# A change to a kernel

A Trainium2 kernel in Tile for eight cores. Each change is traced through the code before it is run; then its result is given, and at the end why.

## The inputs

From the reference program:

~~~python
kernel_name = 'mk_flamingo_gated_d1_seqx_r4_c3582e'
~~~

The reference program's inputs, by name, type and shape, before any split over the cores:

~~~text
x: bfloat16 [16, 256, 512]
ctx_1024: bfloat16 [16, 256, 256]
fside_BxSx2_0: bfloat16 [16, 256, 2]
g_xattn: bfloat16 [1]
g_ffn: bfloat16 [1]
L0_xattn_Wq: bfloat16 [512, 512]
L0_xattn_Wkv: bfloat16 [256, 1024]
L0_xattn_Wout: bfloat16 [512, 512]
L0_xattn_bout: bfloat16 [512]
L0_ffn_gate_w: bfloat16 [512, 8]
L0_ffn_up_w: bfloat16 [512, 2048]
L0_ffn_down_w: bfloat16 [2048, 512]
L0_ffn_expert_weight: bfloat16 [512, 512]
L0_ffn_ln_gamma: bfloat16 [512]
L0_ffn_ln_beta: bfloat16 [512]
~~~

## The kernel

This version passes the check below.

~~~python
import numpy as np
import ml_dtypes
import concourse.bass as bass
from concourse import mybir
from contextlib import ExitStack
BF = mybir.dt.bfloat16
F32 = mybir.dt.float32
I32 = mybir.dt.int32
ACT = mybir.ActivationFunctionType
OP = mybir.AluOpType
ENG = mybir.EngineType
AX = mybir.AxisListType
NB = 2
NTOK = 256
EPS = 1e-5
MAGIC = 12582912.0
LO, HI = 2.0 ** -64, 2.0 ** 64
def input_shard_spec():
    m = ("core_a", "core_b", "hbm")
    return {
        "x": (m, None, None),
        "ctx_1024": (m, None, None),
        "fside_BxSx2_0": (m, None, None),
    }
def _consts():
    freq = 10000.0 ** (-np.arange(4) / 4.0) / (2 * np.pi)
    r = np.arange(16)
    turns = freq[(r % 8) // 2]
    d = np.arange(128)
    even = ((d // 16) % 2 == 0).astype(np.float32)
    w = np.zeros((128, 35), np.float32)
    w[:, 0:16] = turns * np.where(r % 2 == 0, -1.0, 1.0)
    w[:, 16:32] = turns
    w[:, 32] = even
    w[:, 33] = 1 - even
    w[:, 34] = 1.0
    ident = np.eye(128).astype(ml_dtypes.bfloat16)
    return np.concatenate([ident, w.view(ml_dtypes.bfloat16)], 1)
def kernel(tc, ins, outs):
    nc = tc.nc
    out = outs[0]
    cdata = _consts()
    cdram = nc.inline_tensor(cdata, name="consts_d")
    NCOL = cdata.shape[1]
    groups = [list(range(8))]
    with ExitStack() as st:
        P1 = st.enter_context(tc.tile_pool(name="one", bufs=1))
        PW = st.enter_context(tc.tile_pool(name="work", bufs=2))
        PP = st.enter_context(tc.tile_pool(name="probs", bufs=4))
        PS_L = st.enter_context(tc.tile_pool(name="psl", bufs=2, space=bass.MemoryType.PSUM))
        PS_M = st.enter_context(tc.tile_pool(name="psm", bufs=3, space=bass.MemoryType.PSUM))
        PS_1 = st.enter_context(tc.tile_pool(name="ps1", bufs=1, space=bass.MemoryType.PSUM))
        cst = P1.tile([128, NCOL], BF, name="cst")
        x = [P1.tile([128, 2, 512], BF, name=f"x{b}") for b in range(NB)]
        cx = [P1.tile([128, 2, 256], BF, name=f"cx{b}") for b in range(NB)]
        pos = P1.tile([128, NB * 2, 2], BF, name="pos")
        wq = [P1.tile([128, 4, 256], BF, name=f"wq{i}") for i in range(2)]
        wk = [P1.tile([128, 2, 256], BF, name=f"wk{i}") for i in range(2)]
        wv = P1.tile([128, 2, 512], BF, name="wv")
        wo = P1.tile([128, 4, 512], BF, name="wo")
        we = P1.tile([128, 4, 512], BF, name="we")
        wg = P1.tile([128, 4, 8], BF, name="wg")
        wu = [P1.tile([128, 4, 1024], BF, name=f"wu{i}") for i in range(2)]
        wd = [P1.tile([128, 8, 512], BF, name=f"wd{i}") for i in range(2)]
        gx = P1.tile([128, 1], BF, name="gx")
        gf = P1.tile([128, 1], BF, name="gf")
        bo = P1.tile([128, 512], BF, name="bo")
        gam = P1.tile([128, 512], BF, name="gam")
        bet = P1.tile([128, 512], BF, name="bet")
        def bc(ap):
            return ap.unsqueeze(0).to_broadcast([128] + list(ap.shape))
        def rows(ap):
            return ap.rearrange("(k p) n -> p k n", p=128)
        ld = nc.sync.dma_start
        kvv = rows(ins["L0_xattn_Wkv"])
        qv = rows(ins["L0_xattn_Wq"])
        x0v = rows(ins["x"][0])
        ld(out=x[0][:, 0], in_=x0v[:, 0])
        nc.scalar.dma_start(out=cst[:], in_=cdram[:, :])
        ld(out=x[0][:, 1], in_=x0v[:, 1])
        nc.scalar.dma_start(out=pos[:], in_=ins["fside_BxSx2_0"].rearrange("b (t p) d -> p (b t) d", p=128))
        ld(out=cx[0][:], in_=rows(ins["ctx_1024"][0]))
        ld(out=wk[0][:], in_=kvv[:, :, 0:256])
        ld(out=wq[0][:], in_=qv[:, :, 0:256])
        ld(out=wk[1][:], in_=kvv[:, :, 256:512])
        ld(out=wv[:], in_=kvv[:, :, 512:1024])
        ld(out=wq[1][:], in_=qv[:, :, 256:512])
        ld(out=x[1][:], in_=rows(ins["x"][1]))
        ld(out=cx[1][:], in_=rows(ins["ctx_1024"][1]))
        ld(out=gx[:], in_=bc(ins["g_xattn"][:]))
        ld(out=gf[:], in_=bc(ins["g_ffn"][:]))
        ld(out=bo[:], in_=bc(ins["L0_xattn_bout"][:]))
        ld(out=wo[:], in_=rows(ins["L0_xattn_Wout"]))
        upv = rows(ins["L0_ffn_up_w"])
        dnv = rows(ins["L0_ffn_down_w"])
        for i in range(2):
            ld(out=wu[i][:], in_=upv[:, :, i * 1024:(i + 1) * 1024])
        ld(out=wg[:], in_=rows(ins["L0_ffn_gate_w"]))
        ld(out=we[:], in_=rows(ins["L0_ffn_expert_weight"]))
        ld(out=gam[:], in_=bc(ins["L0_ffn_ln_gamma"][:]))
        ld(out=bet[:], in_=bc(ins["L0_ffn_ln_beta"][:]))
        for i in range(2):
            ld(out=wd[i][:], in_=dnv[:, 8 * i:8 * i + 8])
        ident = cst[:, 0:128]
        cf = cst[:, 128:NCOL].bitcast(F32)
        maskf = cf[:, 32:34]
        onesf = cf[:, 34:35]
        Va = P1.tile([128, NB, 2, 32, 17], BF, name="Va")
        tabs = P1.tile([128, NB, 2, NTOK], BF, name="tabs")
        xnT = P1.tile([128, NB, 4, NTOK], BF, name="xnT")
        cT = P1.tile([128, NB, 2, NTOK], BF, name="cT")
        KQ = P1.tile([128, NB, 8, NTOK], BF, name="KQ")
        KM = P1.tile([128, NB, 4, NTOK], BF, name="KM")
        xsT = P1.tile([128, 4, NTOK], BF, name="xsT")
        warm = P1.tile([128, 256], BF, name="warm")
        aT = P1.tile([128, NB, 4, NTOK], BF, name="aT")
        x2 = P1.tile([128, NB, 2, 512], F32, name="x2")
        xnT2 = P1.tile([128, NB, 4, NTOK], BF, name="xnT2")
        ysend = P1.tile([128, NB, 2, 512], BF, name="ysend")
        hT = P1.tile([128, 16, NTOK], BF, name="hT")
        recv = [[P1.tile([128, 8, 512], BF, name=f"recv{b}{t}") for t in range(2)] for b in range(NB)]
        tgx = P1.tile([128, 1], F32, name="tgx")
        tgf = P1.tile([128, 1], F32, name="tgf")
        gamt = P1.tile([128, 512], BF, name="gamt")
        bett = P1.tile([128, 512], F32, name="bett")
        bot = P1.tile([128, 512], F32, name="bot")
        Rall = P1.tile([128, NB, 4, 2, 8], F32, name="Rall")
        mhalf = P1.tile([128, 8], F32, name="mhalf")
        junk = P1.tile([128, 8], F32, name="junk")
        vcopy = nc.vector.tensor_copy
        SHUF = [i ^ 1 for i in range(32)]
        def acopy(o, i):
            nc.scalar.activation(o, i, ACT.Copy)
        def mmtile(shape, dt, name):
            return PS_M.tile(shape, dt, name=name, tag="mm")
        def stats(src):
            s_ = PW.tile([128, 6], F32, name="st", tag="st", bufs=4)
            mv = PW.tile([128, 2], F32, name="mv", tag="mv", bufs=6)
            nc.vector.bn_stats(s_[:], src)
            nc.vector.bn_aggr(mv[:], s_[:])
            ve = PW.tile([128, 1], F32, name="ve", tag="ve", bufs=4)
            rs = PW.tile([128, 1], F32, name="rs", tag="rs", bufs=6)
            nc.gpsimd.tensor_scalar(ve[:], mv[:, 1:2], EPS, None, OP.add)
            nc.gpsimd.tensor_tensor(rs[:], ve[:], mhalf[:, 0:1], OP.pow)
            return mv, rs
        fr = {}
        def x_stats(b, t):
            fr[b, t] = stats(x[b][:, t, :])
        def x_norm(b, t):
            mv, rs = fr[b, t]
            xn = PW.tile([128, 512], BF, name="xn", bufs=3)
            nc.vector.tensor_scalar(xn[:], x[b][:, t, :], mv[:, 0:1], rs[:, 0:1], OP.subtract, OP.mult)
            fr[b, t] = xn
        def transposes(dst, src, n, cp):
            tp_ = mmtile([128, n, 128], BF, "tp_")
            for k in range(n):
                nc.tensor.transpose(tp_[:, k, :], src[:, k * 128:(k + 1) * 128], ident)
            cp(dst, tp_[:])
        def x_front(b, t):
            transposes(xnT[:, b, :, t * 128:(t + 1) * 128], fr[b, t], 4, vcopy)
        def ctx_front(b):
            tp_ = mmtile([128, 2, NTOK], BF, "tpc")
            for t in range(2):
                for k in range(2):
                    nc.tensor.transpose(tp_[:, k, t * 128:(t + 1) * 128], cx[b][:, t, k * 128:(k + 1) * 128], ident)
            acopy(cT[:, b], tp_[:])
        turns = P1.tile([128, 2 * NB, 2, 16], F32, name="turns")
        trig = P1.tile([128, 2 * NB, 2, 8, 16], BF, name="trig")
        def angles1():
            n = 2 * NB
            for f in range(2):
                nc.vector.tensor_tensor(
                    turns[:, :, f, :].rearrange("p n (a e) -> p n a e", a=2),
                    pos[:].unsqueeze(3).to_broadcast([128, n, 2, 8]),
                    cf[:, 16 * f:16 * f + 16].rearrange("p (a e) -> p a e", a=2).unsqueeze(1).to_broadcast([128, n, 2, 8]),
                    OP.mult)
            nc.vector.tensor_scalar(turns[:, :, 1, :], turns[:, :, 1, :], 0.25, None, OP.add)
        def angles2():
            rn = PW.tile([128, 2 * NB, 2, 16], F32, name="rn", tag="rn", bufs=1)
            nc.vector.tensor_scalar(rn[:], turns[:], MAGIC, MAGIC, OP.add, OP.subtract)
            nc.vector.tensor_tensor(turns[:], turns[:], rn[:], OP.subtract)
        def angles3(b):
            n = slice(2 * b, 2 * b + 2)
            nc.scalar.activation(trig[:, n].rearrange("p n f h c -> p (n f) h c"),
                                 turns[:, n].rearrange("p n f c -> p (n f) c").unsqueeze(2).to_broadcast([128, 4, 8, 16]),
                                 ACT.Sin, scale=6.2831845)
        def tables(b):
            tp = mmtile([128, 2, NTOK], F32, "tp")
            for f in range(2):
                for t in range(2):
                    nc.tensor.matmul(tp[:, f, t * 128:(t + 1) * 128],
                                     trig[:, 2 * b + t, f].rearrange("p h c -> p (h c)"),
                                     ident, start=True, stop=True)
            acopy(tabs[:, b], tp[:])
        def proj(b, *slots, pool_add=False, pool_mask=True):
            n = len(slots)
            pr = mmtile([128, n, NTOK], F32, "pr")
            for i, sl in enumerate(slots):
                o, t = sl // 4, sl % 4
                w, rhs, nk = ((wk, cT, 2), (wq, xnT, 4))[o]
                for k in range(nk):
                    nc.tensor.matmul(pr[:, i, :], w[t // 2][:, k, (t % 2) * 128:(t % 2 + 1) * 128], rhs[:, b, k, :],
                                     start=(k == 0), stop=(k == nk - 1))
            raw = PW.tile([128, n, NTOK], BF, name="raw", tag="raw")
            acopy(raw[:], pr[:])
            sh = PW.tile([128, n, NTOK], BF, name="sh", tag="sh")
            nc.vector.stream_shuffle(sh[:], raw[:], SHUF)
            def tab(i):
                return tabs[:, b, i, :].unsqueeze(1).to_broadcast([128, n, NTOK])
            nc.vector.tensor_tensor(raw[:], raw[:], tab(1), OP.mult)
            nc.vector.tensor_tensor(sh[:], sh[:], tab(0), OP.mult)
            step = slots[1] - slots[0] if n == 2 else 1
            add = nc.gpsimd if pool_add else nc.vector
            add.tensor_tensor(KQ[:, b, slots[0]:slots[-1] + 1:step, :], raw[:], sh[:], OP.add)
            for sl in slots:
                if sl < 4:
                    eng = nc.gpsimd if pool_mask else nc.vector
                    eng.tensor_scalar(KM[:, b, sl, :], KQ[:, b, sl, :], maskf[:, 1:2], None, OP.mult)
        def v_proj(b, kt):
            pv = mmtile([128, 512], F32, "pv")
            for k in range(2):
                nc.tensor.matmul(pv[:], cT[:, b, k, kt * 128:(kt + 1) * 128], wv[:, k, :], start=(k == 0), stop=(k == 1))
            acopy(Va[:, b, kt, :, 0:16], pv[:].rearrange("p (h c) -> p h c", c=16))
        U_ps = {}
        an_ = {}
        def scores(b, t, e):
            lg = [PS_L.tile([128, 2, 2, NTOK], F32, name="lg", tag="lg") for _ in range(2)]
            for kt in range(2):
                for j in range(4):
                    r = slice(32 * j, 32 * j + 16 + 16 * e)
                    ks = slice(kt * 128, (kt + 1) * 128)
                    keys = KM[r, b, t, ks] if e else KQ[r, b, t, ks]
                    nc.tensor.matmul(lg[j // 2][:, j % 2, kt, :], keys, KQ[r, b, 4 + t, :], start=True, stop=True,
                                     tile_position=(32 * j, 0))
            prs = []
            for jp in range(2):
                pr = PP.tile([128, 2, 2, NTOK], BF, name="pr_", tag="P")
                nc.scalar.activation(pr[:], lg[jp][:], ACT.Exp, scale=0.25)
                prs.append(pr)
            return prs
        def weigh(b, t, e, prs):
            if e == 0:
                U_ps[b, t] = PS_1.tile([128, 2, 8, 17], F32, name="U", tag="U")
            U = U_ps[b, t]
            for j in range(4):
                hh = 2 * j + e
                for qt in range(2):
                    for kt in range(2):
                        nc.tensor.matmul(U[:, qt, hh, :], prs[j // 2][:, j % 2, kt, qt * 128:(qt + 1) * 128],
                                         Va[:, b, kt, 8 * t + hh, :], start=(kt == 0), stop=(kt == 1),
                                         skip_group_check=True)
            if e == 1:
                R = Rall[:, b, t]
                nc.vector.reciprocal(R, U[:, :, :, 16])
                an = PW.tile([128, 2, 8, 16], BF, name="an")
                nc.vector.tensor_tensor(an[:], U[:, :, :, 0:16], R.unsqueeze(3).to_broadcast([128, 2, 8, 16]), OP.mult)
                an_[b, t] = an
        def attn_T(b, t):
            tp_ = mmtile([128, NTOK], BF, "tpa")
            for qt in range(2):
                nc.tensor.transpose(tp_[:, qt * 128:(qt + 1) * 128], an_[b, t][:, qt].rearrange("p h c -> p (h c)"), ident)
            vcopy(aT[:, b, t, :], tp_[:])
        flags = {}
        def flag(b):
            Rb = Rall[:, b].rearrange("p t q h -> p (t q h)")
            c = PW.tile([128, 64], F32, name="gc", bufs=1)
            nc.vector.tensor_scalar(c[:], Rb, LO, HI, OP.max, OP.min)
            bad = PW.tile([128, 64], F32, name="gbad", bufs=1)
            bs = PW.tile([128, 1], F32, name="gbs")
            nc.vector.scalar_tensor_tensor(bad[:], c[:], 1.0, Rb, OP.mult, OP.not_equal, accum_out=bs[:])
            flags[b] = bs
        def flag2(b):
            pf = mmtile([1, 1], F32, "pf")
            nc.tensor.matmul(pf[:], flags[b][:], onesf, start=True, stop=True)
            fl = PW.tile([1, 1], I32, name="gfl")
            vcopy(fl[:], pf[:])
            flags[b] = fl
        def guard(b):
            rv = nc.values_load(flags[b][0:1, 0:1], engines=(ENG.PE, ENG.Activation, ENG.DVE, ENG.Pool, ENG.SP),
                                min_val=0, max_val=8192)
            with tc.If(rv > 0):
                with tc.For_i(0, 4, 1) as t:
                    qf = PW.tile([128, NTOK], BF, name="qf", bufs=1)
                    vcopy(qf[:], KQ[:, b, bass.ds(t + 4, 1), :].rearrange("p o n -> p (o n)"))
                    kf = PW.tile([128, 2, NTOK], BF, name="kf", bufs=1)
                    vcopy(kf[:, 0], KQ[:, b, bass.ds(t, 1), :].rearrange("p o n -> p (o n)"))
                    vcopy(kf[:, 1], KM[:, b, bass.ds(t, 1), :].rearrange("p o n -> p (o n)"))
                    vf = PW.tile([128, 2, 8, 17], BF, name="vf", bufs=1)
                    vcopy(vf[:], Va[:, b, :, bass.ds(t * 8, 8), :])
                    bank = mmtile([128, 512], F32, "bank")
                    U = bank[:, 0:136].rearrange("p (h c) -> p h c", c=17)
                    ps = bank[:, 136:392]
                    pt = ps[:, 0:128].bitcast(BF)
                    for qt in range(2):
                        qs = slice(qt * 128, qt * 128 + 128)
                        for hh in range(8):
                            j, e = hh // 2, hh % 2
                            r = slice(32 * j, 32 * j + 16 + 16 * e)
                            nc.tensor.matmul(ps, qf[r, qs], kf[r, e, :], start=True, stop=True,
                                             tile_position=(32 * j, 0), skip_group_check=True)
                            mx = PW.tile([128, 1], F32, name="fmx")
                            nc.vector.tensor_reduce(mx[:], ps, AX.X, OP.max)
                            nm = PW.tile([128, 1], F32, name="fnm")
                            nc.vector.tensor_scalar(nm[:], mx[:], -0.25, None, OP.mult)
                            pr = PW.tile([128, NTOK], BF, name="fpr")
                            nc.scalar.activation(pr[:], ps, ACT.Exp, bias=nm[:], scale=0.25)
                            for kt in range(2):
                                nc.tensor.transpose(pt[:, kt * 128:kt * 128 + 128], pr[:, kt * 128:kt * 128 + 128], ident)
                            ptc = PW.tile([128, 2, 128], BF, name="fptc")
                            vcopy(ptc[:].rearrange("p k n -> p (k n)"), pt)
                            for kt in range(2):
                                nc.tensor.matmul(U[:, hh, :], ptc[:, kt, :], vf[:, kt, hh, :],
                                                 start=(kt == 0), stop=(kt == 1), skip_group_check=True)
                        R = PW.tile([128, 8], F32, name="fR")
                        nc.vector.reciprocal(R[:], U[:, :, 16])
                        an = PW.tile([128, 8, 16], BF, name="fan")
                        nc.vector.tensor_tensor(an[:], U[:, :, 0:16], R[:].unsqueeze(2).to_broadcast([128, 8, 16]), OP.mult)
                        nc.tensor.transpose(pt[:, 0:128], an[:].rearrange("p h c -> p (h c)"), ident)
                        vcopy(aT[:, b, bass.ds(t, 1), qs].rearrange("p o n -> p (o n)"), pt[:, 0:128])
        def out_proj(b, t):
            po = mmtile([128, 512], F32, "po")
            for k in range(4):
                nc.tensor.matmul(po[:], aT[:, b, k, t * 128:(t + 1) * 128], wo[:, k, :], start=(k == 0), stop=(k == 3))
            nc.vector.scalar_tensor_tensor(x2[:, b, t, :], po[:], tgx[:, 0:1], x2[:, b, t, :], OP.mult, OP.add)
            fr[b, t] = stats(x2[:, b, t, :])
        def norm2(b, t):
            mv, rs = fr[b, t]
            xn = PW.tile([128, 512], BF, name="xn2", bufs=4)
            nc.vector.tensor_scalar(xn[:], x2[:, b, t, :], mv[:, 0:1], rs[:, 0:1], OP.subtract, OP.mult)
            fr[b, t] = xn
        def mid(b, t):
            transposes(xnT2[:, b, :, t * 128:(t + 1) * 128], fr[b, t], 4, vcopy)
            nc.gpsimd.tensor_tensor(x2[:, b, t, :], x2[:, b, t, :], bett[:], OP.add)
        pd_ = {}
        xs_ = {}
        def gate(b, t):
            tk = slice(t * 128, (t + 1) * 128)
            pg = mmtile([128, 8], F32, "pg")
            for k in range(4):
                nc.tensor.matmul(pg[:], xnT2[:, b, k, tk], wg[:, k, :], start=(k == 0), stop=(k == 3))
            m8 = PW.tile([128, 8], F32, name="m8")
            nc.vector.max(m8[:], pg[:])
            s2 = PW.tile([128, 1], F32, name="s2")
            nc.vector.tensor_tensor(s2[:], m8[:, 0:1], m8[:, 1:2], OP.add)
            xs = PW.tile([128, 512], BF, name="xs")
            nc.scalar.activation(xs[:], fr[b, t][:], ACT.Copy, scale=s2[:, 0:1])
            xs_[b, t] = xs
        def gated(b, t):
            transposes(xsT[:, :, t * 128:(t + 1) * 128], xs_[b, t], 4, acopy)
        def up(b, m2, on_act):
            ph = mmtile([128, 2, NTOK], F32, "ph")
            for mm in range(2):
                m = 2 * m2 + mm
                for k in range(4):
                    nc.tensor.matmul(ph[:, mm, :], wu[m // 8][:, k, (m % 8) * 128:(m % 8 + 1) * 128], xnT2[:, b, k, :],
                                     start=(k == 0), stop=(k == 3))
            r = PW.tile([128, 2, NTOK], BF, name="r")
            if on_act:
                nc.scalar.activation(r[:], ph[:], ACT.Relu)
            else:
                nc.vector.tensor_scalar(r[:], ph[:], 0.0, None, OP.max)
            nc.vector.tensor_tensor(hT[:, 2 * m2:2 * m2 + 2, :], r[:], r[:], OP.mult)
        def down(b, t, part):
            tk = slice(t * 128, (t + 1) * 128)
            if part == 0:
                pd_[b, t] = mmtile([128, 512], F32, "pd")
            pd = pd_[b, t]
            for k in range(8 * part, 8 * part + 8):
                nc.tensor.matmul(pd[:], hT[:, k, tk], wd[k // 8][:, k % 8, :], start=(k == 0), stop=False)
            if part == 1:
                for k in range(4):
                    nc.tensor.matmul(pd[:], xsT[:, k, tk], we[:, k, :], start=False, stop=(k == 3))
        def last(b, t):
            pd = pd_[b, t]
            mv, rs = stats(pd[:])
            y = PW.tile([128, 512], F32, name="y", tag="fy")
            nc.vector.scalar_tensor_tensor(y[:], pd[:], mv[:, 0:1], gamt[:], OP.subtract, OP.mult)
            nc.vector.scalar_tensor_tensor(ysend[:, b, t, :], y[:], rs[:, 0:1], x2[:, b, t, :], OP.mult, OP.add)
        def send(cc, b, t):
            rv = recv[b][t]
            s_ = cc.sems[2 * b + t]
            inc = cc.remote_dma_broadcast_einops(rv[:], ysend[:, b, t, :], remote_sem=s_, repeat="R p f -> S p R f")
            cc.wait_inc(s_, inc, acquire=[rv[:]])
            ov = out.rearrange("(r b) (t p) d -> b t p r d", b=NB, p=128)
            nc.sync.dma_start(out=ov[b, t], in_=rv[:])
        L = lambda f, *a: (lambda: f(*a))
        def prep(i):
            if i == 0:
                nc.scalar.activation(tgx[:], gx[:], ACT.Tanh)
                nc.scalar.activation(tgf[:], gf[:], ACT.Tanh)
                nc.gpsimd.tensor_scalar(bot[:], bo[:], tgx[:, 0:1], None, OP.mult)
            elif i == 1:
                nc.gpsimd.tensor_scalar(gamt[:], gam[:], tgf[:, 0:1], None, OP.mult)
                nc.gpsimd.tensor_scalar(bett[:], bet[:], tgf[:, 0:1], None, OP.mult)
            else:
                b = i - 2
                for t in range(2):
                    nc.gpsimd.tensor_tensor(x2[:, b, t, :], x[b][:, t, :], bot[:], OP.add)
        def attention(b, fill):
            prev = None
            for s in range(8):
                t, e = s // 2, s % 2
                prs = scores(b, t, e)
                if prev is not None:
                    weigh(b, *prev)
                if s >= 3 and e == 1:
                    attn_T(b, t - 1)
                for f in fill[s]:
                    f()
                prev = (t, e, prs)
            weigh(b, *prev)
        def warmup(n):
            wm = mmtile([128, 256], F32, "wm")
            for _ in range(n):
                nc.tensor.matmul(wm[:], warm[:, 0:128], warm[:], start=True, stop=True)
        with tc.manual_schedule(engines={ENG.PE, ENG.DVE, ENG.Activation, ENG.Pool}):
            nc.vector.memset(warm[:], 0.0)
            nc.gpsimd.memset(mhalf[:], -0.5)
            nc.gpsimd.memset(junk[:], 1.0)
            nc.gpsimd.tensor_tensor(junk[:, 0:1], junk[:, 0:1], mhalf[:, 0:1], OP.pow)
            nc.gpsimd.memset(Va[:, :, :, :, 16:17], 1.0)
            nc.scalar.activation(junk[:, 1:2], mhalf[:, 0:1], ACT.Sin)
            warmup(14)
            x_stats(0, 0)
            x_stats(0, 1)
            ctx_front(0)
            angles1()
            x_norm(0, 0)
            angles2()
            angles3(0)
            x_norm(0, 1)
            x_front(0, 0)
            tables(0)
            x_front(0, 1)
            proj(0, 0, pool_mask=False)
            angles3(1)
            proj(0, 4)
            proj(0, 1, 2)
            fill0 = [
                [L(v_proj, 0, 0), L(v_proj, 0, 1), L(proj, 0, 3, 5)],
                [L(proj, 0, 6, 7), L(x_stats, 1, 0), L(ctx_front, 1)],
                [L(x_stats, 1, 1), L(prep, 0), L(tables, 1), L(x_norm, 1, 0)],
                [L(x_norm, 1, 1), L(x_front, 1, 0), L(x_front, 1, 1)],
                [L(v_proj, 1, 0), L(proj, 1, 0, 4), L(prep, 2)],
                [L(v_proj, 1, 1), L(proj, 1, 1, 2)],
                [L(proj, 1, 3, 5)],
                [L(prep, 1)],
            ]
            attention(0, fill0)
            fill1 = [
                [L(flag, 0), L(proj, 1, 6, 7), L(attn_T, 0, 3), L(flag2, 0)],
                [L(guard, 0), L(out_proj, 0, 0), L(out_proj, 0, 1), L(prep, 3)],
                [L(norm2, 0, 0), L(norm2, 0, 1), L(mid, 0, 0), L(mid, 0, 1)],
                [L(up, 0, 0, 1), L(up, 0, 1, 0)],
                [L(up, 0, 2, 1), L(up, 0, 3, 0)],
                [L(up, 0, 4, 1), L(up, 0, 5, 0)],
                [L(gate, 0, 0), L(up, 0, 6, 1), L(gate, 0, 1)],
                [L(up, 0, 7, 0), L(gated, 0, 0), L(gated, 0, 1)],
            ]
            attention(1, fill1)
            flag(1)
            down(0, 0, 0)
            attn_T(1, 3)
            flag2(1)
            down(0, 0, 1)
            guard(1)
            with tc.collective(replica_groups=groups, shared_outs=[recv[b][t][:] for b in range(NB) for t in range(2)],
                               sems=4) as cc:
                out_proj(1, 0)
                out_proj(1, 1)
                down(0, 1, 0)
                norm2(1, 0)
                norm2(1, 1)
                last(0, 0)
                down(0, 1, 1)
                mid(1, 0)
                mid(1, 1)
                last(0, 1)
                send(cc, 0, 0)
                for m2 in range(4):
                    up(1, m2, 1)
                send(cc, 0, 1)
                gate(1, 0)
                gate(1, 1)
                for m2 in range(4, 6):
                    up(1, m2, 1)
                gated(1, 0)
                gated(1, 1)
                for m2 in range(6, 8):
                    up(1, m2, 1)
                down(1, 0, 0)
                down(1, 0, 1)
                last(1, 0)
                send(cc, 1, 0)
                down(1, 1, 0)
                down(1, 1, 1)
                last(1, 1)
                send(cc, 1, 1)
~~~

## The check

Each version is built for the chip and then run in the instruction-level simulator with its race detector on. The run must end, and the outputs must be finite and agree with the reference within bounds. A version can fail by a data race, a semaphore race, a deadlock, NaN or inf, wrong values, a read of memory that it has not written, or a refusal by the build. The simulator fills memory that was never written with NaN and refuses most reads of bytes that still belong to an earlier tile. Tile gives a tile its slot at its first write; tiles of one tag take their slots in the order in which the code first writes them, while other ready work may be reordered; a deadlock over slots is found when the kernel is built.

## Change 1, to the kernel above

~~~diff
--- before.py
+++ after.py
@@ -3,6 +3,8 @@
 import concourse.bass as bass
 from concourse import mybir
 from contextlib import ExitStack
+from concourse.kernels.custom_comms.operand import get_peer_info
+from concourse.libnrt import PhysicalAddress, logical_to_physical_core_id
 BF = mybir.dt.bfloat16
 F32 = mybir.dt.float32
 I32 = mybir.dt.int32
@@ -379,10 +381,21 @@
         def send(cc, b, t):
             rv = recv[b][t]
             s_ = cc.sems[2 * b + t]
-            inc = cc.remote_dma_broadcast_einops(rv[:], ysend[:, b, t, :], remote_sem=s_, repeat="R p f -> S p R f")
-            cc.wait_inc(s_, inc, acquire=[rv[:]])
-            ov = out.rearrange("(r b) (t p) d -> b t p r d", b=NB, p=128)
-            nc.sync.dma_start(out=ov[b, t], in_=rv[:])
+            ov = out.rearrange("(r b) (t p) d -> b t p r d", b=NB, p=128)[b, t]
+            for arm in tc.SwitchCoreId([ENG.Pool, ENG.SP]):
+                rank = arm.logical % 8
+                if rank:
+                    node = arm.node_id_4
+                    home = PhysicalAddress.from_phys(logical_to_physical_core_id(arm.logical - rank, node), node_id=node)
+                    peer = get_peer_info(arm.pa, home)
+                    cc.remote_dma(rv[:, rank], ysend[:, b, t, :], remote_sem=s_, pid=home.pnc, routing_id=home.rid,
+                                  dma_engine_mask=peer.peer_dma_mask)
+                else:
+                    if (b, t) == (0, 0):
+                        cc.wait_entry_barrier(synchronizes=[rv[:]])
+                    cc.wait_inc(s_, 7 * 16, acquire=[rv[:]])
+                    nc.sync.dma_start(out=ov[:, 0], in_=ysend[:, b, t, :])
+                    nc.sync.dma_start(out=ov[:, 1:], in_=rv[:, 1:])
         L = lambda f, *a: (lambda: f(*a))
         def prep(i):
             if i == 0:
~~~

### Trace

1. Hunks in order.
 - Hunk 1 imports `get_peer_info`, `PhysicalAddress` and `logical_to_physical_core_id`. It touches no memory.
 - Hunk 2 rewrites the body of `send`. The broadcast of `ysend[:, b, t, :]` into slot R of `recv[b][t]` on all eight cores goes. A switch on the core id over `[ENG.Pool, ENG.SP]` replaces it. Seven arms send to rank 0, and one arm waits, then stores.
 - Buffers are `recv[b][t]` [128, 8, 512] BF, `ysend` [128, 2, 2, 512] BF, `out` and `cc.sems[0..3]`. No tile, pool tag or PSUM bank is added.

2. The names. `rank = arm.logical % 8`, and the replica group is `list(range(8))`, so ranks 0 to 7 match group positions. Rank 0 skips the branch through `if rank:`. For logical 3, `arm.logical - rank` is 0; for logical 7 it is 0. All seven senders therefore name the same home. `get_peer_info(arm.pa, home)` supplies a DMA mask, and `home.pnc` and `home.rid` address the destination. The signatures and bodies of these helpers are not printed; nothing shown contradicts the way they are called.

3. Shapes of the send. `rv[:, rank]` is [128, 512] BF and `ysend[:, b, t, :]` is [128, 512] BF, 1024 bytes per partition on both sides. Rank 1 writes bytes 1024 to 2047 of each partition of the home's tile, rank 4 writes 4096 to 5119, and rank 7 writes 7168 to 8191. No two senders overlap, and slot 0 has no writer. Partitions come from dim 0 on both sides, so the access patterns are of the legal kind.

4. Shapes of the store. `ov` is now the view indexed at `[b, t]`, with dims p, r, d = [128, 8, 512]. `ov[:, 0]` is [128, 512] against `ysend[:, b, t, :]`, and `ov[:, 1:]` is [128, 7, 512] against `rv[:, 1:]`. Row index r selects `(r b)`, so rank 3 with b = 1 lands in batch row 7, as the removed broadcast had it with `R p f -> S p R f`. Does any read touch the never-written slot 0? The only read is `rv[:, 1:]`; the `acquire=[rv[:]]` names the whole tile but is an ordering declaration, not a load. Slot 0 is safe.

5. Semaphore count. Calls are (0,0) on `sems[0]`, (0,1) on `sems[1]`, (1,0) on `sems[2]` and (1,1) on `sems[3]`. Each is used once, so no round shares a count with another. On the home, seven transfers of 16 give 112, and the wait is `7 * 16` = 112. The Trainium skill's DMA page warns that an intermediate value tells nothing about which bytes have landed, while the full count does. Here 112 is the full total of all seven, so an early engine of rank 7 cannot stand in for a late engine of rank 2. The engine mask could be a worry: fewer engines might post fewer than 16. That page says that a DMA's semaphore takes 16 whatever the number of engines; whether the remote form under a mask keeps this is inside `cc.remote_dma`, which is not printed.

6. Senders and semaphores. On ranks 1 to 7 nothing increments their own `s_`, and no wait on it remains for them, because `cc.wait_inc` sits only in the `else` arm. There is no orphaned wait and so no hang from the removed broadcast.

7. Entry barrier. A remote write into the home's `recv` must not precede the home's entry into the collective. The broadcast formerly carried any such handling. The home no longer sends, so it would never meet the barrier by sending; the line `cc.wait_entry_barrier(synchronizes=[rv[:]])` at (0,0) covers that. It names only `recv[0][0]`, though the other three tiles are also remote targets. Is there an earlier local access to them? `recv` tiles have one slot each under unique names in `P1`, and no line before `send` writes or reads them. There is nothing local for the other three to be ordered after. On the sender side, whether `cc.remote_dma` waits for the ready signal lies in unseen code.

8. Source ordering. `ysend[:, b, t, :]` is written once by the DVE line in `last(b, t)` and read by the remote DMA or by the home's SP store. Each `send` follows its `last` in the code, so Tile records the dependence. Each of the four slices is written once, so no later write overtakes a pending read.

9. Deadlock. The home's (0,0) arm waits for 112 on an engine out of Pool and SP. Suppose Pool stalls there. Later Pool work is the `ve` and `rs` lines of `stats` in `last(1, 0)` and `last(1, 1)`. On ranks 1 to 7, `send(cc, 0, 0)` depends on `last(0, 0)`, which needs only local work and the entry signal. The home's entry signal belongs to the collective's start, before its wait. So senders reach (0,0) without anything from the home's later code. The same holds for (0,1), (1,0) and (1,1); senders never wait for home data. No cycle closes.

10. Switch neighbours. The guard's `tc.If` blocks stand before the collective, so no arm nests in them. The arms contain DMA and waits only, no PE, DVE or ACT instruction, in line with the listed engines. `manual_schedule` covers Pool, which keeps program order: `mid(1, 1)` additions and the `last(0, 1)` statistics precede `send(cc, 0, 0)`. SP has only its loads before. No crossbar transpose is present, so the hang condition with remote writes is not met.

11. Output coverage. The old code stored the gathered rows on every core; now only rank 0 does. Is `out` checked on each core, which would leave ranks 1 to 7 with unwritten memory? The printed code gives a shard spec for inputs only. The output's shape covers all eight ranks, and the deciding harness line is left out. Home's two stores cover r = 0 and r = 1 to 7 for all four (b, t), which is the complete result once.

12. Weighing. Counts, shapes, row order and waits agree. The remaining risks are the unseen output collection, which could turn unwritten copies into NaN, and the unseen sender-side barrier. The riskiest new access is the home's read of `rv[:, 1:]`; `cc.wait_inc(s_, 7 * 16, acquire=[rv[:]])` closes it. The forecast is that the version should pass, with moderate confidence.

Verdict before the run: it passes the check (chance of passing: 60 in 100).

### Result

The version deadlocked.

~~~text
concourse.bass_interp.DeadlockException: Deadlock detected!
 Core 0 deadlocked waiting for Sem101 (collective_0_88), sem=80 is_ge 112 in instruction I-17755
 Core 0 deadlocked waiting for Sem97 (barrier_Pool_Activation_PE_DVE_SP_release), sem=0 is_ge 1 in instruction I-17516
~~~

## Trying a fix

Core 0's first line says that Sem101, a collective slot, stands at 80 while 112 is required; its second line, the barrier at 0 of 1, follows from that wait. No core from 1 to 7 is listed, so their sends likely ended and 80 is the whole total. The change announces `7 * 16`, but each send carries `dma_engine_mask=peer.peer_dma_mask`. Step 5 raised that doubt and left it open. Likely a masked send posts one increment per engine: 16 from each of three near peers and 8 from each of four far ones, 48 + 32 = 80. The repair must announce what the senders post. The same line serves all four slots, whose sends have equal masks and shapes. Changing the count keeps the routes that the masks choose.

~~~diff
--- before.py
+++ after.py
@@ -394,5 +394,5 @@
                     if (b, t) == (0, 0):
                         cc.wait_entry_barrier(synchronizes=[rv[:]])
-                    cc.wait_inc(s_, 7 * 16, acquire=[rv[:]])
+                    cc.wait_inc(s_, 3 * 16 + 4 * 8, acquire=[rv[:]])
                     nc.sync.dma_start(out=ov[:, 0], in_=ysend[:, b, t, :])
                     nc.sync.dma_start(out=ov[:, 1:], in_=rv[:, 1:])
~~~

With 80 announced, the count that the message shows satisfies the wait, and because 80 is the whole total, no send can be missing from it. The split into 16 and 8 is inferred. If two sends of 16 went astray instead, their slots would stay unwritten and the store would read unwritten memory. The entry barrier or the output collection may also hide a second fault. The arithmetic fits seven senders well, so a pass is more likely than not. Chance of passing: 72 in 100.

The patched version passed the check.

The run confirms that 80 suffices on all four slots and that the outputs agree; this version was not run on a chip. It cures the fault in the simulator without more order and gives up nothing of the change. It does not test the split into 16 and 8, which guesses at unprinted masks. "No send can be missing from it" did not follow from the message; the right outputs now bear it out.

## Why change 1 failed

The deciding rule comes from the message and the code: a wait must ask for no more than its senders add. Before the change the count came from the call itself: `inc = cc.remote_dma_broadcast_einops(...)`, then `cc.wait_inc(s_, inc, ...)`, so the wait could not differ from what the transfer announced.

`cc.wait_inc` holds no engine by default. The dependent read of `rv[:, 1:]` waits for the count, and announced counts are also waited for at the kernel's end; which of these `I-17755` is, the message does not say.

On a chip, an unmet wait hangs. What a masked remote transfer adds there is not settled by the simulator's run, so the chip's total stays open, and the constant is fixed to this layout.

The trace in hindsight. Step 5 went wrong. It asked the right question, "fewer engines might post fewer than 16", then leaned on the 16 of the Trainium skill's DMA page, which describes SWDGE and HWDGE completions. It left the masked remote form to unseen code, and step 12 turned it into "Counts, shapes, row order and waits agree".

The printed code gave two signs: the mask argument itself, and the removed `inc`, a returned count replaced by a hand-written constant. Step 9 built its argument on 112 being reachable, and pictured the wait stalling Pool, though `cc.wait_inc` by default executes nothing.

Step 10's "SP has only its loads before" is also false: `guard` lists `ENG.SP` in `values_load`. Step 6 is false where it says that on ranks 1 to 7 no wait on their own `s_` remains and nothing raises it: the join after the switch pads the sending arms up to the largest announced count, and the kernel's end waits for announced counts. Its conclusion that those ranks do not hang holds, since the message lists only core 0. The output coverage worry of step 11 and the sender barrier worry of step 12 did not show: the patched version has the same lines and passed.

To carry over. When a change replaces a collective whose returned `inc` fed the wait by masked point-to-point sends with a literal count, establish what each masked send adds to `remote_sem` and sum over the senders before trusting senders times 16.
